# A change to a kernel

A Trainium2 kernel in raw Bass. Each change is traced through the code before it is run; then its result is given, and at the end why.

## The inputs

From the reference program:

~~~python
kernel_name = 'mk_vit_tower_cls_d4_tok_img256_r4_79922d'
~~~

The reference program's inputs, by name, type and shape:

~~~text
x: float32 [64, 128, 64, 3]
cls_tok: float32 [1, 1, 64]
L0_tok_ln0_g: float32 [192]
L0_tok_ln0_b: float32 [192]
L0_tok_ln1_g: float32 [128]
L0_tok_ln1_b: float32 [128]
L0_tok_conv1_w: float32 [128, 128, 5, 3]
L0_tok_conv1_b: float32 [128]
L0_tok_conv2_w: float32 [128, 128, 5, 2]
L0_tok_conv2_b: float32 [128]
L0_tok_conv3_w: float32 [256, 128, 5, 2]
L0_tok_conv3_b: float32 [256]
L0_tok_out_w: float32 [128, 64]
L0_tok_out_b: float32 [64]
L0_attn_W_embed: float32 [3, 192, 64]
L0_attn_b_embed: float32 [3, 192]
L0_attn_W_out: float32 [64, 192]
L0_attn_b_out: float32 [64]
L0_ffn_Wg: float32 [64, 8]
L0_ffn_bg: float32 [8]
L0_ffn_W1: float32 [8, 64, 128]
L0_ffn_b1: float32 [8, 128]
L0_ffn_W2: float32 [8, 128, 64]
L0_ffn_b2: float32 [8, 64]
L1_attn_Wq: float32 [4, 64, 64]
L1_attn_Wk: float32 [4, 64, 64]
L1_attn_Wv: float32 [4, 64, 64]
L1_attn_Wo: float32 [4, 64, 64]
L1_attn_bo: float32 [4, 64]
L1_attn_g1: float32 [4, 64]
L1_attn_b1: float32 [4, 64]
L1_attn_W1: float32 [4, 64, 256]
L1_attn_bf1: float32 [4, 256]
L1_attn_W2: float32 [4, 256, 64]
L1_attn_bf2: float32 [4, 64]
L1_attn_g2: float32 [4, 64]
L1_attn_b2: float32 [4, 64]
L1_ffn_attention_mask: float32 [8, 1, 1, 1024]
L1_ffn_wr: float32 [64, 1]
L1_ffn_br: float32 [1]
L1_ffn_w1: float32 [64, 256]
L1_ffn_b1: float32 [256]
L1_ffn_w2: float32 [256, 64]
L1_ffn_b2: float32 [64]
L2_attn_Wq: float32 [64, 64]
L2_attn_bq: float32 [64]
L2_attn_Wk: float32 [64, 64]
L2_attn_bk: float32 [64]
L2_attn_Wv: float32 [64, 64]
L2_attn_bv: float32 [64]
L2_attn_Wo: float32 [64, 64]
L2_attn_bo: float32 [64]
L2_ffn_ln1_w: float32 [64]
L2_ffn_ln2_w: float32 [64]
L2_ffn_wq: float32 [64, 64]
L2_ffn_wk: float32 [32, 64]
L2_ffn_wv: float32 [32, 64]
L2_ffn_wo: float32 [64, 64]
L2_ffn_router_w: float32 [8, 64]
L2_ffn_w1: float32 [8, 170, 64]
L2_ffn_w2: float32 [8, 64, 170]
L2_ffn_w3: float32 [8, 170, 64]
L3_attn_wq: float32 [1024, 64]
L3_attn_wkv: float32 [128, 64]
L3_attn_wo: float32 [64, 1024]
L3_attn_q_norm_w: float32 [64]
L3_attn_k_norm_w: float32 [64]
L3_ffn_gate_w: float32 [64, 8]
L3_ffn_gate_b: float32 [8]
L3_ffn_w1: float32 [8, 64, 256]
L3_ffn_b1: float32 [8, 256]
L3_ffn_w2: float32 [8, 256, 64]
L3_ffn_b2: float32 [8, 64]
~~~

## The kernel

This version passes the check below. Parts that the changes do not touch are left out, as marked.

~~~python
from contextlib import ExitStack, contextmanager
import numpy as np
import concourse.bass as bass
from concourse import mybir
F32 = mybir.dt.float32
BF16 = mybir.dt.bfloat16
ALU = mybir.AluOpType
ACT = mybir.ActivationFunctionType
AX = mybir.AxisListType.X
P = 128
D = 64
HALVES = 2
PAIRS = 32
SEQ = 129
COLS = PAIRS * SEQ
TILE = 344
TILES = COLS // TILE
CHUNK = 96
CHUNKS = COLS // CHUNK
EXPERTS = 8
BANK = 512
# ... lines 22 to 25 left out
        self.sem, self.base, self.total = handle, CREDIT, 0
    def at(self, k):
        return k + self.base
# ... lines 29 to 33 left out
class Phase:
    def __init__(self, tower, stack):
        self.tower, self.nc, self.stack = tower, tower.nc, stack
# ... lines 37 to 39 left out
    def sb(self, name, shape, dtype=F32):
        return self.stack.enter_context(self.nc.sbuf_tensor(f"{self.tag}_{name}", shape, dtype))
    def ps(self, name, shape=(P, BANK), dtype=F32):
        return self.stack.enter_context(self.nc.psum_tensor(f"{self.tag}_{name}_ps", list(shape), dtype))
    def counts(self, total):
        s = self.tower.free.pop(0)
        s.total = total
        self.used.append(s)
        return s
# ... lines 49 to 51 left out
        ph = Phase(tower, stack)
# ... lines 53 to 60 left out
        for name, shape, source in spec:
# ... lines 62 to 66 left out
def network(stack, tower, name, extra=None):
# ... lines 68 to 73 left out
def norm_phase(tower, src, dst, eps, center=True, gamma=None, beta=None, clip=None, residual=False, loads=()):
# ... lines 75 to 82 left out
        loaded = ph.counts(16 * len(loads))
# ... lines 84 to 89 left out
            def _(sp):
                for buf, name in loads:
                    sp.dma_start(buf[:], tower.dram[name]).then_inc(loaded.sem, 16)
                if loads:
                    sp.wait_ge(loaded.sem, loaded.at(16 * len(loads)))
# ... lines 95 to 137 left out
            def _(dve):
                for t in range(TILES):
                    dve.wait_ge(rooted.sem, rooted.at(t + 1))
                    if gamma is None:
                        ins = dve.tensor_tensor(dst[:, cols(t)], values(t), rstd[t % ring][:], ALU.mult)
                    else:
                        ins = dve.scalar_tensor_tensor(dst[:, cols(t)], values(t), gamma, rstd[t % ring][:],
                                                       ALU.mult, ALU.mult)
                    ins.then_inc(scaled.sem, 1)
            @block.gpsimd
            def _(pool):
                for t in range(TILES if beta is not None or clip is not None or residual else 0):
                    pool.wait_ge(scaled.sem, scaled.at(t + 1))
                    if residual:
                        pool.tensor_tensor(src[:, cols(t)], src[:, cols(t)], dst[:, cols(t)], ALU.add)
                    elif beta is not None:
                        pool.tensor_scalar(dst[:, cols(t)], dst[:, cols(t)], beta, None, ALU.add)
                    else:
                        pool.tensor_scalar(dst[:, cols(t)], dst[:, cols(t)], -clip, clip, ALU.max, ALU.min)
# ... lines 157 to 159 left out
def gate_phase(tower, x, gate, top, weighted, rows_t, unmarked=None):
# ... lines 161 to 167 left out
        shape = [CHUNK, CHUNKS, HALVES, EXPERTS]
# ... lines 169 to 192 left out
            def _(pool):
                pool.memset(wide[:], 0.0).then_inc(cleared.sem, 1)
# ... lines 195 to 211 left out
            def _(act):
                if top == 1 or weighted:
                    act.wait_ge(v.sem, v.at(5))
                    act.activation(e_x[:], e_x[:], ACT.Exp).then_inc(exped.sem, 1)
                for n, (c0, k) in enumerate(groups):
                    act.wait_ge(turned.sem, turned.at(n + 1))
                    act.activation(rows_t[:, c0 * CHUNK:(c0 + k) * CHUNK], turn_ps[n % 4][:, 0:k * CHUNK],
                                   ACT.Copy).then_inc(copied.sem, 1)
# ... lines 220 to 276 left out
def mlp_phase(tower, net, func, x, finish, load, experts=None):
# ... lines 278 to 284 left out
        y_ps = [ph.ps(f"y{u}") for u in range(2)]
# ... lines 286 to 367 left out
            def _(dve):
                for t in range(TILES):
                    u = t % 2
                    if experts:
                        dve.wait_ge(y_done.sem, y_done.at(t + 1))
                    else:
                        dve.wait_ge(down_done.sem, down_done.at((t + 1) * blocks * HALVES))
                    if finish.broadcast:
                        dve.wait_ge(aux_ready.sem, aux_ready.at(t + 1))
                    finish.vector(dve, y_ps[u][:, 0:TILE], aux_sb and aux_sb[u], cols(t), t).then_inc(
                        y_read.sem, 1)
# ... lines 379 to 387 left out
    def __init__(self, acc, bias=None):
        self.acc, self.bias = acc, bias
# ... lines 390 to 402 left out
        sizes.update(wq_turned=[P, P], wk_turned=[P, P], cos_sin=[P, 2, SEQ])
# ... lines 404 to 410 left out
def small_attention_phase(tower, src, acc, w, causal, out_bias=None):
    nc = tower.nc
    two = range(HALVES)
# ... lines 414 to 471 left out
        def first(j):
            return slice(j * SEQ, j * SEQ + P)
# ... lines 474 to 498 left out
            def _(sp):
                sp.wait_ge(last_ready.sem, last_ready.at(1))
                sp.dma_start(last_row_all[:].rearrange("a (j c) -> a j c", c=P), last_val[:]).then_inc(
                    rows_landed.sem, 16)
                if not causal:
                    sp.wait_ge(last_masked.sem, last_masked.at(1))
                for h in range(0 if causal else HEADS):
                    sp.dma_start(last_row[h:h + 1, :].rearrange("a (j c) -> a j c", c=P),
                                 last_val_head[:, h, :]).then_inc(rows_landed.sem, 16)
# ... lines 508 to 837 left out
WIDE_Q = Q_HEADS * D
BATCHES = HALVES * PAIRS
HALF_SEQ = P // 2
EARLY, LATE = 0, 1
def shared_front_phase(tower, src, w, keys_t, val, end_t, end_row, last_val_t):
    nc = tower.nc
    two = range(HALVES)
    rounds, per = 8, 4
    with phase(tower) as ph:
# ... lines 847 to 853 left out
        last = ph.sb("last", [BATCHES, WIDE_Q + D])
# ... lines 855 to 889 left out
        with nc.Block() as block:
# ... lines 891 to 997 left out
            def _(act):
# ... lines 999 to 1008 left out
                for n in range(rounds):
# ... lines 1010 to 1013 left out
                    if n == 1:
                        act.wait_ge(l_summed.sem, l_summed.at(1))
                        act.activation(last_stat[:], last_stat[:], ACT.Ln, scale=1.0 / D,
                                       bias=eps[0:BATCHES, :]).then_inc(
# ... lines 1018 to 1111 left out
def shared_main_phase(tower, src, acc, w, keys_t, val, end_t, end_row, last_val_t):
    nc = tower.nc
    two = range(HALVES)
    ring_q, ring_p, ring_o = 3, 2, 3
    with phase(tower) as ph:
# ... lines 1117 to 1134 left out
        landed = [ph.counts(32 * len(range(r, PAIRS, 3))) for r in range(3)]
# ... lines 1136 to 1173 left out
        with nc.Block() as block:
            @block.sync
            def _(sp):
                sp.dma_start(val_high[half(1), :, :], val[half(0), :, :]).then_inc(raised.sem, 16)
                for j in range(PAIRS):
                    if j >= 3:
                        sp.wait_ge(projected.sem, projected.at(2 * (j - 2)))
                    for g in two:
                        sp.dma_start(swapped[j % 3][half(g), :], src[half(1 - g), j * SEQ:j * SEQ + P]).then_inc(
                            landed[j % 3].sem, 16)
            @block.tensor
            def _(pe):
# ... lines 1186 to 1205 left out
                def turn_queries(n, c):
                    to, made = start_round((f"q{c}", n))
# ... lines 1208 to 1213 left out
                def score(n):
# ... lines 1215 to 1227 left out
                    def block_of(p, ty, i):
                        q = q_t[n % 2][half(p), ty, 2 * i:2 * i + 2, :].rearrange("p m t -> p (m t)")
                        c, wide = 4 * p + i, HALF_SEQ * (1 + ty)
                        ps = late_ps if ty == LATE else early_ps
# ... lines 1232 to 1250 left out
                def turn_late(n, c):
                    to, made = start_round((f"late{c}", n))
# ... lines 1253 to 1257 left out
                def turn_early(n):
                    to, made = start_round(("early", n))
# ... lines 1260 to 1289 left out
                def output(j):
                    to, made = start_round(("y", j))
# ... lines 1292 to 1297 left out
                def end_round(x):
                    to, made = start_round(("end", x))
# ... lines 1300 to 1346 left out
            def _(pool):
# ... lines 1348 to 1353 left out
                def norm(n):
                    r = heads(rot[n % ring_q][:])
                    pool.wait_ge(added.sem, added.at(2 * n + 2))
                    pool.wait_ge(rooted.sem, rooted.at(n + 1))
                    pool.tensor_tensor(r, r, root[n % ring_q][:, :, None].to_broadcast([P, Q_HEADS, D]),
                                       ALU.mult).then_inc(normed.sem, 1)
# ... lines 1360 to 1527 left out
def shared_attention(tower, nc, src, acc, w):
    with ExitStack() as stack:
        def keep(name, shape):
            return stack.enter_context(nc.sbuf_tensor(name, shape, F32))
# ... lines 1532 to 1539 left out
        def _(dve):
            dve.tensor_tensor(acc[:], acc[:], x[:], ALU.add)
# ... lines 1542 to 1545 left out
def linear_attention_phase(tower, hn, acc, maps, out_bias):
# ... lines 1547 to 1550 left out
    with phase(tower) as ph:
        wq, wk, wv, wo = [maps[n] for n in ("wq", "wk", "wv", "wo")]
        two, three = range(2), range(3)
# ... lines 1554 to 1565 left out
        k_ps, qt_ps, q_ps, c_ps, at_ps, y_ps = [ph.ps(n) for n in ("k", "qt", "q", "c", "at", "y")]
# ... lines 1567 to 1572 left out
        def first(t):
            return t * TRIO * SEQ
# ... lines 1575 to 1578 left out
        def slab(t, i):
            rows = -(-wide(t) // slabs[t])
            start = min(i * rows, wide(t) - rows)
            return start, rows
        def grouped(t, buf):
            rows = slab(t, 0)[1]
# ... lines 1585 to 1589 left out
        def per_group(t, buf):
            rows = slab(t, 0)[1]
# ... lines 1592 to 1595 left out
        with nc.Block() as block:
            @block.tensor
            def _(pe):
# ... lines 1599 to 1603 left out
                def queries(t):
                    if t >= 1:
                        pe.wait_ge(q_lowered.sem, q_lowered.at(t))
                    for i in range(slabs[t]):
                        start, rows = slab(t, i)
# ... lines 1609 to 1640 left out
                def turn_queries(t):
# ... lines 1642 to 1644 left out
                    for i in range(slabs[t]):
                        start, rows = slab(t, i)
# ... lines 1647 to 1683 left out
            def _(act):
# ... lines 1685 to 1700 left out
                def exp_keys(t):
# ... lines 1702 to 1705 left out
                    for j in range(pairs[t]):
                        ins = act.activation(ek[t % 2][:, j, :], k_ps[:, j * SEQ:(j + 1) * SEQ], ACT.Exp,
                                             bias=low[t % 2][:, j:j + 1], accum_out=total[t % 2][:, j:j + 1])
                    ins.then_inc(k_exped.sem, 1)
                def exp_queries(t):
                    act.wait_ge(q_lowered.sem, q_lowered.at(t + 1))
                    rows = slab(t, 0)[1]
# ... lines 1713 to 1730 left out
            def _(dve):
# ... lines 1732 to 1743 left out
                def lower_queries(t):
# ... lines 1745 to 1752 left out
                    dve.tensor_tensor(grouped(t, flat(t)), grouped(t, qt_ps), spread, ALU.subtract).then_inc(
# ... lines 1754 to 1800 left out
            def _(pool):
                for t in range(TRIOS):
                    pool.wait_ge(q_inverted.sem, q_inverted.at(t + 1))
                    _, spread = per_group(t, q_sum)
                    pool.tensor_tensor(grouped(t, flat(t)), grouped(t, flat(t)), spread, ALU.mult).then_inc(
                        q_scaled.sem, 1)
# ... lines 1807 to 1814 left out
                def _(dve):
                    xj = x[:].rearrange("p (j t) -> p j t", t=SEQ)
                    dve.tensor_tensor(xj, xj, pos[:, None, :].to_broadcast([P, PAIRS, SEQ]), ALU.add)
# ... lines 1818 to 1829 left out
class WeightedAddTo:
    def __init__(self, tower, acc, bias, weight_rows, rows, finite=False):
        self.acc, self.bias, self.weights, self.rows = acc, bias, weight_rows, rows
        self.tower, self.finite = tower, finite
    def load(self, ph):
        self.tmp = [ph.sb(f"weighted{u}", [P, TILE]) for u in range(2)]
        self.made = ph.counts(TILES)
# ... lines 1837 to 1847 left out
    def vector(self, dve, y, aux, cols, t):
        u, step = t % 2, t + 1
        tmp = self.tmp[u]
        dve.scalar_tensor_tensor(tmp[:], y, self.bias, aux[:], ALU.add,
                                 ALU.mult).then_inc(self.made.sem, 1)
        dve.wait_ge(self.made.sem, self.made.at(step))
# ... lines 1854 to 1863 left out
        dve.tensor_tensor(ends[:, 0, :], ends[:, 0, :], ends[:, 1, :], ALU.add).then_inc(self.joined.sem, 1)
        dve.wait_ge(self.joined.sem, self.joined.at(step))
# ... lines 1866 to 1869 left out
def half_ffn(tower, nc, h, x, column):
    with ExitStack() as stack:
# ... lines 1872 to 1875 left out
        rows = stack.enter_context(nc.sbuf_tensor("mod_rows", [HALVES, COLS], F32))
        with phase(tower) as ph:
# ... lines 1878 to 1882 left out
            made = ph.counts(TILES)
# ... lines 1884 to 1888 left out
            with nc.Block() as block:
                @block.sync
                def _(sp):
                    sp.wait_ge(copied.sem, copied.at(TILES))
                    for g in range(HALVES):
                        sp.dma_start(weight[PAIRS * g:PAIRS * (g + 1), :],
                                     rows[g:g + 1, :].rearrange("a (j t) -> a j t", t=SEQ)).then_inc(
# ... lines 1896 to 1902 left out
                def _(pe):
                    for n in range(TILES):
                        pe.wait_ge(copied.sem, copied.at(n - 3))
                        pe.matmul(w_ps[n % 4][0:HALVES, 0:TILE], wr[:], x[:, n * TILE:(n + 1) * TILE],
                                  start=True, stop=True).then_inc(made.sem, 1)
                @block.scalar
                def _(act):
                    for n in range(TILES):
                        act.wait_ge(made.sem, made.at(n + 1))
                        act.activation(rows[:, n * TILE:(n + 1) * TILE], w_ps[n % 4][0:HALVES, 0:TILE],
                                       ACT.Identity, bias=br[:, 0:1]).then_inc(copied.sem, 1)
# ... lines 1914 to 1939 left out
def gated_experts_phase(tower, hn, rows_t, x, acc, w):
    nc = tower.nc
    lag, ring_w, ring_x, ring_h = 2, 8, 4, 3
    two = range(HALVES)
    order = [u for pair in range(EXPERTS // 2) for u in ((2 * pair,), (2 * pair + 1,), (2 * pair, 2 * pair + 1))]
# ... lines 1945 to 1947 left out
    with phase(tower) as ph:
# ... lines 1949 to 1953 left out
        y_ps = [ph.ps(f"y{u}") for u in range(2)]
        landed = [ph.counts(32 * TILES) for _ in range(ring_w)]
# ... lines 1956 to 1969 left out
        with nc.Block() as block:
            @block.sync
            def _(sp):
# ... lines 1973 to 1975 left out
                for x in range(uses):
# ... lines 1977 to 1979 left out
                    for g in two:
                        sp.dma_start(row[x % ring_w][half(g), :], outside[g, e:e + 1, cols(t)].to_broadcast(
                            [D, TILE])).then_inc(landed[x % ring_w].sem, 16)
            @block.gpsimd
            def _(pool):
                for x in range(uses):
                    t = x // EXPERTS
                    pool.wait_ge(landed[x % ring_w].sem, landed[x % ring_w].at(32 * (x // ring_w + 1)))
                    if x >= ring_x:
                        pool.wait_ge(c_made.sem, c_made.at(HALVES * (last_of(x - ring_x) + 1)))
                    pool.tensor_tensor(weighted[x % ring_x][:], hn[:, cols(t)], row[x % ring_w][:],
                                       ALU.mult).then_inc(weigh_done.sem, 1)
# ... lines 1992 to 2032 left out
            def _(act):
                for n in range(units):
                    for g in two:
                        act.wait_ge(a_made.sem, a_made.at(HALVES * n + g + 1))
                        if n >= 2:
                            act.wait_ge(hid_ready.sem, hid_ready.at(HALVES * (n - 2) + g + 1))
                        act.activation(silu[n % 2][g][:], a_of(n, g)[:, 0:TILE], ACT.Silu).then_inc(silu_ready.sem, 1)
# ... lines 2040 to 2074 left out
def capacity_phase(tower, rows_t, scale_rows, pick):
    nc = tower.nc
    with phase(tower) as ph:
        before = ph.sb("before", [P, 1])
# ... lines 2079 to 2083 left out
        made = ph.counts(TILES)
        copied = ph.counts(TILES)
        scaled = ph.counts(TILES)
        with nc.Block() as block:
# ... lines 2088 to 2104 left out
            def _(pe):
                pe.wait_ge(v.sem, v.at(5))
                for n in range(TILES):
                    pe.wait_ge(scaled.sem, scaled.at(n - 1))
                    at = slice(n * TILE, (n + 1) * TILE)
                    pe.matmul(kept_ps[n % 2][0:HALVES, 0:TILE], pick[:, 0, :], count[:, at],
                              start=True, stop=True)
                    pe.matmul(prob_ps[n % 2][0:HALVES, 0:TILE], pick[:, 1, :], rows_t[:, at],
                              start=True, stop=True).then_inc(made.sem, 1)
            @block.scalar
            def _(act):
                for n in range(TILES):
                    act.wait_ge(made.sem, made.at(n + 1))
                    act.wait_ge(scaled.sem, scaled.at(n - 1))
                    act.activation(kept[n % 2][:], kept_ps[n % 2][0:HALVES, 0:TILE],
                                   ACT.Copy).then_inc(copied.sem, 1)
def capacity_ffn(tower, nc, h, x):
    with ExitStack() as stack:
# ... lines 2123 to 2131 left out
        mlp_phase(tower, net, ACT.Relu, x, finish, finish.load, Experts(rows_t, unmarked, 2))
JOINTS = 64
TAPS_H = 5
ROWS_PADDED = JOINTS + TAPS_H - 1
TOKENS_IN = SEQ - 1
def tokenizer_phase(tower, h, column):
    nc, two, three = tower.nc, range(2), range(3)
    widths = (192, 192, 128, 128)
    with phase(tower) as ph:
# ... lines 2141 to 2151 stand in the diff
        moments = [ph.sb(f"moments{k}", [P, HALVES, 2]) for k in range(4)]
        rstd = [ph.sb(f"rstd{k}", [P, HALVES]) for k in range(4)]
# ... lines 2154 to 2173 stand in the diff
                        sp.wait_ge(centered[0].sem, centered[0].at(t - 2))
                    sp.wait_ge(landed.sem, landed.at(16 * t))
# ... lines 2176 to 2221 stand in the diff
                    for g in range(HALVES):
                        mm = pe.matmul(y_ps[t % 2][:, 256:384], ow[:, g, :], turned_s[t % 2][:, g, :],
                                       start=g == 0, stop=g == 1)
                    mm.then_inc(y_made.sem, 1)
                for s in range(PAIRS + 3):
                    if s < PAIRS:
                        first(s)
                    if s >= 3:
                        turn(s - 3)
                    if 1 <= s < PAIRS + 1:
                        second(s - 1)
                    if s >= 3:
# ... lines 2234 to 2239 stand in the diff
                def inverse(k, t):
                    scalar.wait_ge(measured[k].sem, measured[k].at(t + 1))
                    scalar.activation(rstd[k][:], moments[k][:, :, 1], ACT.Ln, bias=tower.eps[1e-5]).then_inc(
# ... lines 2243 to 2268 stand in the diff
                    scalar.wait_ge(turned.sem, turned.at(t + 1))
                    if t >= 2:
                        scalar.wait_ge(y_made.sem, y_made.at(t - 1))
                    scalar.activation(turned_s[t % 2][:], y_ps[t % 2][:, 0:256].rearrange("p (g n) -> p g n", g=2),
                                      ACT.Copy).then_inc(turned_copied.sem, 1)
                def write(t):
                    scalar.wait_ge(y_made.sem, y_made.at(t + 1))
                    scalar.activation(h[:, t * SEQ + 1:(t + 1) * SEQ], y_ps[t % 2][:, 256:384],
# ... lines 2277 to 2291 stand in the diff
                    if 1 <= s < PAIRS + 1:
# ... lines 2293 to 2305 stand in the diff
                    dve.wait_ge(counted[k].sem, counted[k].at(t + 1))
                    dve.memset(held[:], 0.0)
# ... lines 2308 to 2320 stand in the diff
                    both = lambda m: table[:, m:m + 1, :].to_broadcast([P, HALVES, n])
                    dve.tensor_tensor(scaled_by[k][:], normed[k][:], both(0), ALU.mult).then_inc(scaled[k].sem, 1)
                    dve.wait_ge(scaled[k].sem, scaled[k].at(t + 1))
# ... lines 2324 to 2347 stand in the diff
FOLDED = 2 * P + 1
def thirds_weights(stack, tower):
    return Held(stack, tower, "thirds", [
        ("fold", [P, WIDE_HEADS, SLICES, FOLDED], "L0_fold"), ("bias", [P, WIDE_HEADS, SLICES, D], "L0_bias")])
def thirds_fold_phase(tower, w, maps, v_bias):
    nc = tower.nc
    with phase(tower) as ph:
        map_ps = [ph.ps(f"map{n}") for n in range(WIDE_HEADS)]
        bias_ps = ph.ps("bias")
        folded, spread = ph.counts(WIDE_HEADS), ph.counts(1)
        with nc.Block() as block:
            @block.tensor
            def _(pe):
# ... lines 2361 to 2365 left out
                for i in range(WIDE_HEADS):
                    for x in range(2):
                        n = (2 * i + x) % WIDE_HEADS
                        for c in range(SLICES):
                            mm = pe.matmul(bias_ps[D * x:D * x + D, i * P:(i + 1) * P], w["bias"][:, n, c, :],
# ... lines 2371 to 2373 left out
            def _(act):
                for n in range(WIDE_HEADS):
                    act.wait_ge(folded.sem, folded.at(n + 1))
                    act.activation(maps[:, n, :], map_ps[n][:, 0:FOLDED], ACT.Copy)
            @block.vector
            def _(dve):
                dve.wait_ge(spread.sem, spread.at(1))
                dve.tensor_copy(v_bias[:].rearrange("p i n -> p (i n)"), bias_ps[:, 0:WIDE_HEADS * P])
def thirds_attention_phase(tower, h, xn, maps, v_bias, out_bias):
    nc, heads = tower.nc, WIDE_HEADS
    two, three = range(2), range(3)
    steps, slots = PAIRS // 2, 2 * heads
    wide = slots * THIRD
    with phase(tower) as ph:
# ... lines 2388 to 2395 left out
        y_ps = [ph.ps(f"y{x}") for x in two]
# ... lines 2397 to 2411 left out
        with nc.Block() as block:
# ... lines 2413 to 2479 left out
            def _(act):
                def add_bias(t):
# ... lines 2482 to 2485 left out
                    for n in range(heads):
                        ins = act.activation(by_head[:, :, n, :], z_ps[:, n * 2 * THIRD:(n + 1) * 2 * THIRD]
                                             .rearrange("p (j k) -> p j k", j=2), ACT.Identity,
                                             bias=maps[:, n, 2 * P:2 * P + 1])
# ... lines 2490 to 2493 left out
                def copy_turned(t):
# ... lines 2495 to 2497 left out
                    act.activation(prob_t[t % 2][:], t_ps[:, 0:heads * P].rearrange("p (i k) -> p i k", k=P),
                                   ACT.Copy).then_inc(turned_read.sem, 1)
# ... lines 2500 to 2507 left out
            def _(dve):
                def lower(t):
# ... lines 2510 to 2516 left out
                    dve.tensor_tensor(weighed(t), scores(t), by_slot(peak[t % 2]), ALU.subtract).then_inc(
# ... lines 2518 to 2531 left out
                def add(t):
                    dve.wait_ge(y_made.sem, y_made.at(t + 1))
                    to = h[:, 2 * t * SEQ:2 * (t + 1) * SEQ].rearrange("p (i x k) -> p x i k", x=2, k=THIRD)
# ... lines 2535 to 2549 left out
            def _(pool):
                for r in two:
                    pool.memset(z_s[r][:, wide:wide + D], 0.0)
                for r in three:
                    ins = pool.memset(prob[r][:], 0.0)
                ins.then_inc(padded.sem, 1)
                for t in range(steps):
                    pool.wait_ge(inverted.sem, inverted.at(t + 1))
                    pool.tensor_tensor(weighed(t), weighed(t), by_slot(total[t % 2]), ALU.mult).then_inc(
                        scaled.sem, 1)
# ... lines 2560 to 2567 left out
    for h, at in enumerate(q_at):
# ... lines 2569 to 2572 left out
    stack = lambda w: np.stack([diag(w[:, h]) for h in range(heads)], 1)
# ... lines 2574 to 2581 left out
        at = slice(k * P, (k + 1) * P)
# ... lines 2583 to 2586 left out
def lay_out_layers(a, t, f):
    two = lambda v: np.concatenate([v, v])
# ... lines 2589 to 2622 left out
    order = np.concatenate([np.arange(0, D, 2), np.arange(1, D, 2)])
    wq = f("L3_attn_wq").T.reshape(D, Q_HEADS, D)[:, :, order].reshape(D, WIDE_Q)
    wkv = f("L3_attn_wkv").T
    a["L3a_wq"], a["L3a_wkv"] = two(wq), two(np.concatenate([wkv[:, order], wkv[:, D:]], 1))
    a["L3a_norm_w"] = np.broadcast_to(np.stack([f("L3_attn_k_norm_w"), f("L3_attn_q_norm_w")])[:, order], (P, 2, D))
# ... lines 2628 to 2631 left out
    a["L3a_turn"], a["L3a_turn_last"] = turn[:P], np.broadcast_to(turn[P], (BATCHES, 2, D))
    wo = f("L3_attn_wo").reshape(D, 4, 2, 2, D)
    a["L3a_wo"] = wo.transpose(2, 4, 3, 1, 0).reshape(P, MS, D)
    a["L3a_wo_end"] = wo.transpose(3, 4, 1, 2, 0).reshape(P, MS, D)
# ... lines 2636 to 2638 left out
    w1, w3, w2 = f("L2_ffn_w1"), f("L2_ffn_w3"), f("L2_ffn_w2")
    ups, rests = [], []
    for w in (w1, w3):
# ... lines 2642 to 2647 left out
    a["L2m_w1_rest"], a["L2m_w3_rest"] = rests[0].reshape(P, EXPERTS // 2, P), rests[1]
# ... lines 2649 to 2651 left out
    rest = rest.reshape(EXPERTS // 2, P, D)
    lower = [m for k in range(EXPERTS // 2) for m in (down[2 * k, :P], down[2 * k + 1, :P], rest[k])]
    a["L2m_w2"] = np.stack(lower, 1)
    pick = np.zeros((P, 2, HALVES))
    for g in range(HALVES):
        pick[D * g:D * g + 8, 0, g] = 1.0
        pick[D * g + 8:D * g + 16, 1, g] = 1.0
    a["L3_pick"] = pick
    tap = lambda w: f(w).transpose(1, 2, 3, 0).reshape(P, -1, f(w).shape[0])
# ... lines 2661 to 2670 stand in the diff
        [diag(we[n, D * c:D * c + D]), diag(columns[:, D * c:D * c + D].T),
         np.tile(be[n, D * c:D * c + D], HALVES)[:, None]], 1) for c in range(3)], 1) for n in range(3)], 1)
    a["L0_bias"] = np.stack([np.stack([np.broadcast_to(np.tile(be[n, D * c:D * c + D], HALVES)[:, None], (P, D))
                                       for c in range(3)], 1) for n in range(3)], 1)
SEMAPHORES = 64
def tower_program(nc, dram, out, stages):
    with ExitStack() as stack:
        handles = [nc.alloc_semaphore(name=f"signal{n}") for n in range(SEMAPHORES)]
        tower = Tower(nc, dram, handles)
        def keep(name, shape, dtype=F32):
            return stack.enter_context(nc.sbuf_tensor(name, shape, dtype))
        h = keep("h", [P, COLS])
        xn = keep("xn", [P, COLS])
        tower.ident, tower.center, tower.average = [keep(n, [P, P]) for n in ("ident", "center", "average")]
        tower.rank8 = keep("rank8", [P, EXPERTS])
        tower.head_blocks = keep("head_blocks", [P, D])
        tower.spread2 = keep("spread2", [HALVES, P])
        tower.later = keep("later", [P, SEQ], BF16)
        tower.place2, tower.later2 = keep("place2", [P, P], BF16), keep("later2", [P, P], BF16)
        tower.place = keep("place", [P, P], BF16)
        tower.ones = keep("ones", [P, P], BF16)
        tower.banish = keep("banish", [P, EXPERTS, P], BF16)
        columns = keep("columns", [P, len(COLUMNS)])
        eps_cols = keep("eps_cols", [P, 3])
        tower.eps = {1e-5: eps_cols[:, 0:1], 1e-6: eps_cols[:, 1:2], 1.1920929e-07: eps_cols[:, 2:3]}
        def column(name):
            n = COLUMNS.index(name)
            return columns[:, n:n + 1]
        early = stack.enter_context(ExitStack())
        wide = [early.enter_context(nc.sbuf_tensor(f"wide_{n}", shape, F32)) for n, shape in (
            ("later", [P, SEQ]), ("place", [P, P]), ("banish", [P, EXPERTS, P]), ("place2", [P, P]),
            ("later2", [P, P]))]
        loaded = nc.alloc_semaphore(name="constants_loaded")
        stored = nc.alloc_semaphore(name="output_stored")
        with nc.Block() as block:
            @block.sync
            def _(sp):
                consts = [(tower.ident, "ident"), (tower.center, "center"), (tower.average, "average"),
# ... lines 2709 to 2713 left out
                for buf, name in consts:
                    sp.dma_start(buf[:], dram[name]).then_inc(loaded, 16)
                for s in handles:
                    sp.sem_inc(s, CREDIT)
                sp.wait_ge(loaded, 16 * len(consts))
            @block.gpsimd
            def _(pool):
                pool.memset(tower.ones[:], 1.0)
                for n, eps in enumerate((1e-5, 1e-6, 1.1920929e-07)):
                    pool.memset(eps_cols[:, n:n + 1], eps)
        with nc.Block() as block:
            @block.vector
            def _(dve):
                for narrow, of in zip((tower.later, tower.place, tower.banish, tower.place2, tower.later2), wide):
                    dve.tensor_copy(narrow[:], of[:])
# ... lines 2729 to 2731 left out
        if "L0_attn" in stages:
            with ExitStack() as held:
                maps = held.enter_context(nc.sbuf_tensor("thirds_maps", [P, WIDE_HEADS, FOLDED], F32))
# ... lines 2735 to 2769 left out
            def _(sp):
                sp.dma_start(out, h[:]).then_inc(stored, 16)
                sp.wait_ge(stored, 16)
# ... lines 2773 to 2784 left out
def lay_out(t):
    f = lambda name: np.asarray(t[name])
    two = lambda v: np.concatenate([v, v])
# ... lines 2788 to 2810 left out
    for p, w1, b1, w2, b2 in (("L0", "L0_ffn_W1", "L0_ffn_b1", "L0_ffn_W2", "L0_ffn_b2"),
                              ("L3", "L3_ffn_w1", "L3_ffn_b1", "L3_ffn_w2", "L3_ffn_b2")):
        w1, b1, w2, b2 = f(w1), f(b1), f(w2), f(b2)
# ... lines 2814 to 2840 left out
~~~

## The check

Each version is built for the chip and then run in the instruction-level simulator with its race detector on. The run must end, and the outputs must be finite and agree with the reference within bounds. A version can fail by a data race, a semaphore race, a deadlock, NaN or inf, wrong values, a read of memory that it has not written, or a refusal by the build. The simulator fills memory that was never written with NaN and refuses most reads of bytes that still belong to an earlier tile.

## Change 1, to the kernel above

~~~diff
--- before.py
+++ after.py
@@ -2141,11 +2141,17 @@
         c1w, c2w = ph.sb("c1w", [P, 15, P]), ph.sb("c2w", [P, 10, P])
         c3w, ow = ph.sb("c3w", [P, 10, 2, P]), ph.sb("ow", [P, HALVES, P])
         ln0 = ph.sb("ln0", [P, 2, 192])
-        ln1 = ph.sb("ln1", [P, 2, 128])
-        tables = (ln0, ln0, ln1, ln1)
+        ln1, ln1_planes = ph.sb("ln1", [P, 2, 128]), ph.sb("ln1_planes", [P, 2, 128])
+        tables = (ln0, ln0, ln1_planes, ln1)
+        c1_less = ph.sb("c1_less", [P, 2, TAPS_H, P])
+        c2_sum = ph.sb("c2_sum", [P, TAPS_H, P])
         x_in = [ph.sb(f"x{r}", [P, HALVES, 192]) for r in three]
+        conv_in = [[ph.sb(f"in{k}{r}", [P, n, HALVES, JOINTS]) for r in two] for k, n in enumerate((4, 3, 2))]
+        side_less = [ph.sb(f"side_less{r}", [P, 2, HALVES, JOINTS]) for r in two]
+        common = [[ph.sb(f"common{k}{r}", [P, HALVES, JOINTS]) for r in two] for k in (1, 2)]
+        joined = [[ph.sb(f"joined{k}{r}", [P, 2, HALVES, JOINTS]) for r in two] for k in (1, 2)]
         act = [[ph.sb(f"act{k}{r}", [P, HALVES, widths[k]]) for r in two] for k in (1, 2, 3)]
-        ready_s = [[ph.sb(f"ready{k}{r}", [P, HALVES, widths[k]]) for r in two] for k in range(4)]
+        last = [ph.sb(f"last{r}", [P, HALVES, 128]) for r in two]
         normed = [ph.sb(f"normed{k}", [P, HALVES, widths[k]]) for k in range(4)]
         scaled_by = [ph.sb(f"scaled{k}", [P, HALVES, widths[k]]) for k in range(4)]
         stats = [ph.sb(f"stats{k}", [P, HALVES, 6]) for k in range(4)]
@@ -2154,20 +2160,25 @@
         turned_s = [ph.sb(f"turned{r}", [P, HALVES, 128]) for r in two]
         held = ph.sb("held", [P, 1])
         c1_ps, c2_ps, c3_ps, y_ps = [[ph.ps(f"{n}{r}") for r in two] for n in ("c1", "c2", "c3", "y")]
-        loaded, landed = ph.counts(16 * 6), ph.counts(16 * PAIRS)
+        loaded, landed = ph.counts(16 * 7), ph.counts(16 * PAIRS)
+        derived = ph.counts(1)
         conv1, conv2, conv3, relu1, relu2, relu3 = [ph.counts(PAIRS) for _ in range(6)]
+        paired, lessened = ph.counts(PAIRS), ph.counts(PAIRS)
+        common_read, joined_made = [[ph.counts(PAIRS) for _ in two] for _ in two]
         counted, measured, logged, rooted, centered, scaled, ready = [
             [ph.counts(PAIRS) for _ in range(4)] for _ in range(7)]
         turned, turned_copied, y_made, y_written = [ph.counts(PAIRS) for _ in range(4)]
-        def joints(buf, width):
-            return buf.rearrange("p g (j w) -> p g j w", w=width)
+        def planes(ap):
+            return ap.rearrange("p g (w j) -> p w g j", j=JOINTS)
+        def bank(ps, n):
+            return ps[:, 0:n * P].rearrange("p (w g j) -> p w g j", g=HALVES, j=JOINTS)
         with nc.Block() as block:
             @block.sync
             def _(sp):
                 for t in range(2):
                     sp.dma_start(x_in[t][:], tower.dram["tok_x"][t]).then_inc(landed.sem, 16)
                 for buf, name in ((ln0, "tok_ln0"), (c1w, "tok_c1w"), (c2w, "tok_c2w"), (ln1, "tok_ln1"),
-                                  (c3w, "tok_c3w"), (ow, "tok_ow")):
+                                  (ln1_planes, "tok_ln1_planes"), (c3w, "tok_c3w"), (ow, "tok_ow")):
                     sp.dma_start(buf[:], tower.dram[name]).then_inc(loaded.sem, 16)
                 for t in range(2, PAIRS):
                     if t >= 3:
@@ -2176,46 +2187,56 @@
                     sp.dma_start(x_in[t % 3][:], tower.dram["tok_x"][t]).then_inc(landed.sem, 16)
             @block.tensor
             def _(pe):
-                pe.wait_ge(loaded.sem, loaded.at(96))
-                def taps(to, src, weights, width_in, width_out, reach, side):
-                    order = sorted(((kh, kw) for kh in range(TAPS_H) for kw in range(reach)),
-                                   key=lambda tap: (tap[0] != 2, tap[1] != side))
-                    for n, (kh, kw) in enumerate(order):
-                        j0, j1 = max(0, 2 - kh), min(JOINTS, JOINTS + 2 - kh)
-                        w0, w1 = max(0, side - kw), min(width_out, width_in + side - kw)
-                        mm = pe.matmul(to[:, :, j0:j1, w0:w1], weights(kh * reach + kw),
-                                       src[:, :, j0 + kh - 2:j1 + kh - 2, w0 + kw - side:w1 + kw - side],
-                                       start=n == 0, stop=n == len(order) - 1)
-                    return mm
+                pe.wait_ge(loaded.sem, loaded.at(112))
+                pe.wait_ge(derived.sem, derived.at(1))
+                order = (2, 0, 1, 3, 4)
+                def rows(kh):
+                    j0, j1 = max(0, 2 - kh), min(JOINTS, JOINTS + 2 - kh)
+                    return slice(j0, j1), slice(j0 + kh - 2, j1 + kh - 2)
+                def tap(to, weights, src, kh, start, stop):
+                    out_rows, in_rows = rows(kh)
+                    return pe.matmul(to[:, :, :, out_rows], weights, src[:, :, :, in_rows], start=start, stop=stop)
                 def first(t):
-                    pe.wait_ge(ready[0].sem, ready[0].at(t + 1))
+                    pe.wait_ge(paired.sem, paired.at(t + 1))
                     if t >= 2:
                         pe.wait_ge(relu1.sem, relu1.at(t - 1))
-                    to = c1_ps[t % 2][:, 0:384].rearrange("p (g j w) -> p g j w", g=2, w=3)
-                    taps(to, joints(ready_s[0][t % 2][:], 3), lambda k: c1w[:, k, :], 3, 3, 3, 1).then_inc(
-                        conv1.sem, 1)
+                        pe.wait_ge(joined_made[0].sem, joined_made[0].at(t - 1))
+                    to, x = bank(c1_ps[t % 2], 4), conv_in[0][t % 2]
+                    for n, kh in enumerate(order):
+                        tap(to[:, 2:4], c1w[:, 3 * kh + 1, :], x[:, 2:4], kh, n == 0, False)
+                        tap(to[:, 0:1], c1_less[:, 1, kh, :], x[:, 1:2], kh, False, False)
+                        tap(to[:, 1:2], c1_less[:, 0, kh, :], x[:, 0:1], kh, False, False)
+                        tap(to[:, 1:2], c1w[:, 3 * kh + 2, :], x[:, 2:3], kh, False, False)
+                        mm = tap(to[:, 2:3], c1w[:, 3 * kh, :], x[:, 1:2], kh, False, n == TAPS_H - 1)
+                    mm.then_inc(conv1.sem, 1)
                 def second(t):
-                    pe.wait_ge(ready[1].sem, ready[1].at(t + 1))
+                    pe.wait_ge(lessened.sem, lessened.at(t + 1))
                     if t >= 2:
-                        pe.wait_ge(relu2.sem, relu2.at(t - 1))
-                    to = c2_ps[t % 2][:, 0:256].rearrange("p (g j w) -> p g j w", g=2, w=2)
-                    taps(to, joints(ready_s[1][t % 2][:], 3), lambda k: c2w[:, k, :], 3, 2, 2, 0).then_inc(
-                        conv2.sem, 1)
+                        pe.wait_ge(joined_made[1].sem, joined_made[1].at(t - 1))
+                    to, x, side = bank(c2_ps[t % 2], 3), conv_in[1][t % 2], side_less[t % 2]
+                    for n, kh in enumerate(order):
+                        tap(to[:, 2:3], c2_sum[:, kh, :], x[:, 1:2], kh, n == 0, False)
+                        for w in two:
+                            mm = tap(to[:, w:w + 1], c2w[:, 2 * kh + w, :], side[:, w:w + 1], kh, False,
+                                     n == TAPS_H - 1 and w == 1)
+                    mm.then_inc(conv2.sem, 1)
                 def third(t):
                     pe.wait_ge(ready[2].sem, ready[2].at(t + 1))
                     if t >= 2:
                         pe.wait_ge(relu3.sem, relu3.at(t - 1))
+                    to, x = bank(c3_ps[t % 2], 2), conv_in[2][t % 2]
                     for part in two:
-                        to = c3_ps[t % 2][:, part * P:part * P + P].rearrange("p (g j w) -> p g j w", g=2, w=1)
-                        mm = taps(to, joints(ready_s[2][t % 2][:], 2), lambda k: c3w[:, k, part, :], 2, 1, 2, 0)
+                        for n, kh in enumerate(order):
+                            for w in two:
+                                mm = tap(to[:, part:part + 1], c3w[:, 2 * kh + w, part, :], x[:, w:w + 1], kh,
+                                         n == 0 and w == 0, n == TAPS_H - 1 and w == 1)
                     mm.then_inc(conv3.sem, 1)
                 def turn(t):
                     pe.wait_ge(ready[3].sem, ready[3].at(t + 1))
                     if t >= 2:
                         pe.wait_ge(y_written.sem, y_written.at(t - 1))
                     for g in range(HALVES):
-                        mm = pe.transpose(y_ps[t % 2][:, g * P:(g + 1) * P], ready_s[3][t % 2][:, g, :],
-                                          tower.ident[:])
+                        mm = pe.transpose(y_ps[t % 2][:, g * P:(g + 1) * P], last[t % 2][:, g, :], tower.ident[:])
                     mm.then_inc(turned.sem, 1)
                 def project(t):
                     pe.wait_ge(turned_copied.sem, turned_copied.at(t + 1))
@@ -2234,6 +2255,23 @@
                         project(s - 3)
                     if 2 <= s < PAIRS + 2:
                         third(s - 2)
+            @block.gpsimd
+            def _(pool):
+                for s in range(PAIRS + 1):
+                    if s < PAIRS:
+                        x = conv_in[0][s % 2]
+                        pool.wait_ge(ready[0].sem, ready[0].at(s + 1))
+                        pool.tensor_tensor(x[:, 3, :, :], x[:, 0, :, :], x[:, 1, :, :], ALU.add).then_inc(paired.sem, 1)
+                    if s >= 1:
+                        t = s - 1
+                        x = conv_in[1][t % 2]
+                        pool.wait_ge(ready[1].sem, ready[1].at(t + 1))
+                        if t >= 2:
+                            pool.wait_ge(conv2.sem, conv2.at(t - 1))
+                        for w in two:
+                            ins = pool.tensor_tensor(side_less[t % 2][:, w, :, :], x[:, 2 * w, :, :], x[:, 1, :, :],
+                                                     ALU.subtract)
+                        ins.then_inc(lessened.sem, 1)
             @block.scalar
             def _(scalar):
                 scalar.preload_act_table_set("natural_log_exp_and_others")
@@ -2243,26 +2281,35 @@
                         logged[k].sem, 1)
                     scalar.wait_ge(logged[k].sem, logged[k].at(t + 1))
                     scalar.activation(rstd[k][:], rstd[k][:], ACT.Exp, scale=-0.5).then_inc(rooted[k].sem, 1)
+                def share(k, t):
+                    made, ps, plane = ((conv1, c1_ps, 3), (conv2, c2_ps, 2))[k]
+                    scalar.wait_ge(made.sem, made.at(t + 1))
+                    if t >= 2:
+                        scalar.wait_ge(joined_made[k].sem, joined_made[k].at(t - 1))
+                    scalar.activation(common[k][t % 2][:], bank(ps[t % 2], plane + 1)[:, plane, :, :],
+                                      ACT.Copy).then_inc(common_read[k].sem, 1)
                 def first(t):
-                    scalar.wait_ge(conv1.sem, conv1.at(t + 1))
+                    to = planes(act[0][t % 2][:])
                     if t >= 2:
                         scalar.wait_ge(centered[1].sem, centered[1].at(t - 1))
-                    scalar.activation(act[0][t % 2][:], c1_ps[t % 2][:, 0:384].rearrange("p (g n) -> p g n", g=2),
-                                      ACT.Relu, bias=column("tok_c1b")).then_inc(relu1.sem, 1)
+                    scalar.activation(to[:, 2, :, :], bank(c1_ps[t % 2], 3)[:, 2, :, :], ACT.Relu,
+                                      bias=column("tok_c1b"))
+                    scalar.wait_ge(joined_made[0].sem, joined_made[0].at(t + 1))
+                    scalar.activation(to[:, 0:2, :, :], joined[0][t % 2][:], ACT.Relu,
+                                      bias=column("tok_c1b")).then_inc(relu1.sem, 1)
                 def second(t):
-                    scalar.wait_ge(conv2.sem, conv2.at(t + 1))
                     if t >= 2:
                         scalar.wait_ge(centered[2].sem, centered[2].at(t - 1))
-                    scalar.activation(act[1][t % 2][:], c2_ps[t % 2][:, 0:256].rearrange("p (g n) -> p g n", g=2),
-                                      ACT.Relu, bias=column("tok_c2b")).then_inc(relu2.sem, 1)
+                    scalar.wait_ge(joined_made[1].sem, joined_made[1].at(t + 1))
+                    scalar.activation(planes(act[1][t % 2][:]), joined[1][t % 2][:], ACT.Relu,
+                                      bias=column("tok_c2b")).then_inc(relu2.sem, 1)
                 def third(t):
                     scalar.wait_ge(conv3.sem, conv3.at(t + 1))
                     if t >= 2:
                         scalar.wait_ge(centered[3].sem, centered[3].at(t - 1))
                     for part in two:
                         ins = scalar.activation(act[2][t % 2][:, :, part * 64:part * 64 + 64],
-                                                c3_ps[t % 2][:, part * 128:part * 128 + 128]
-                                                .rearrange("p (g n) -> p g n", g=2),
+                                                bank(c3_ps[t % 2], 2)[:, part, :, :],
                                                 ACT.Relu, bias=column(f"tok_c3b{part}"))
                     ins.then_inc(relu3.sem, 1)
                 def copy_turned(t):
@@ -2277,15 +2324,19 @@
                                       ACT.Identity, bias=column("tok_out_b")).then_inc(y_written.sem, 1)
                 inverse(0, 0)
                 for s in range(PAIRS + 3):
+                    if s >= 3:
+                        inverse(3, s - 3)
                     if s + 1 < PAIRS:
                         inverse(0, s + 1)
                     if s < PAIRS:
+                        share(0, s)
                         first(s)
                     if s >= 3:
                         copy_turned(s - 3)
                     if s < PAIRS:
                         inverse(1, s)
                     if 1 <= s < PAIRS + 1:
+                        share(1, s - 1)
                         second(s - 1)
                     if s >= 3:
                         write(s - 3)
@@ -2293,13 +2344,18 @@
                         inverse(2, s - 1)
                     if 2 <= s < PAIRS + 2:
                         third(s - 2)
-                        inverse(3, s - 2)
             @block.vector
             def _(dve):
                 dve.tensor_copy(h[:].rearrange("p (j t) -> p j t", t=SEQ)[:, :, 0],
                                 column("cls").to_broadcast([P, PAIRS]))
-                def norm(k, t, src):
-                    n, table = widths[k], tables[k]
+                dve.wait_ge(loaded.sem, loaded.at(112))
+                by_tap = c1w[:].rearrange("p (h w) n -> p w h n", w=3)
+                for side in two:
+                    dve.tensor_tensor(c1_less[:, side, :, :], by_tap[:, 2 * side, :, :], by_tap[:, 1, :, :],
+                                      ALU.subtract)
+                by_tap = c2w[:].rearrange("p (h w) n -> p w h n", w=2)
+                dve.tensor_tensor(c2_sum[:], by_tap[:, 0, :, :], by_tap[:, 1, :, :], ALU.add).then_inc(derived.sem, 1)
+                def measure(k, t, src):
                     for g in range(HALVES):
                         ins = dve.bn_stats(stats[k][:, g, :], src[:, g, :])
                     ins.then_inc(counted[k].sem, 1)
@@ -2308,13 +2364,13 @@
                     for g in range(HALVES):
                         ins = dve.bn_aggr(moments[k][:, g, :], stats[k][:, g, :])
                     ins.then_inc(measured[k].sem, 1)
+                def apply(k, t, src):
+                    n, table = widths[k], tables[k]
                     dve.wait_ge(rooted[k].sem, rooted[k].at(t + 1))
                     for g in range(HALVES):
                         ins = dve.tensor_scalar(normed[k][:, g, :], src[:, g, :], moments[k][:, g, 0:1],
                                                 rstd[k][:, g:g + 1], ALU.subtract, ALU.mult)
                     ins.then_inc(centered[k].sem, 1)
-                    if k == 0 and t == 0:
-                        dve.wait_ge(loaded.sem, loaded.at(96))
                     dve.wait_ge(centered[k].sem, centered[k].at(t + 1))
                     if t >= 1:
                         dve.wait_ge(ready[k].sem, ready[k].at(t))
@@ -2324,24 +2380,47 @@
                     if t >= 2:
                         user = (conv1, conv2, conv3, turned)[k]
                         dve.wait_ge(user.sem, user.at(t - 1))
-                    dve.tensor_tensor(ready_s[k][t % 2][:], scaled_by[k][:], both(1), ALU.add).then_inc(
-                        ready[k].sem, 1)
+                    if k == 3:
+                        ins = dve.tensor_tensor(last[t % 2][:], scaled_by[k][:], both(1), ALU.add)
+                    else:
+                        ins = dve.tensor_tensor(conv_in[k][t % 2][:, 0:n // JOINTS, :, :], planes(scaled_by[k][:]),
+                                                planes(both(1)), ALU.add)
+                    ins.then_inc(ready[k].sem, 1)
+                def join(k, t):
+                    ps = (c1_ps, c2_ps)[k]
+                    relu = (relu1, relu2)[k]
+                    dve.wait_ge(common_read[k].sem, common_read[k].at(t + 1))
+                    if t >= 2:
+                        dve.wait_ge(relu.sem, relu.at(t - 1))
+                    dve.tensor_tensor(joined[k][t % 2][:], bank(ps[t % 2], 2), common[k][t % 2][:, None, :, :]
+                                      .to_broadcast([P, 2, HALVES, JOINTS]), ALU.add).then_inc(joined_made[k].sem, 1)
                 def inputs(t):
                     dve.wait_ge(landed.sem, landed.at(16 * max(t + 1, 2)))
-                    norm(0, t, x_in[t % 3])
+                    measure(0, t, x_in[t % 3])
                 inputs(0)
-                for s in range(PAIRS + 2):
+                apply(0, 0, x_in[0])
+                for s in range(PAIRS + 3):
+                    if s >= 3:
+                        dve.wait_ge(relu3.sem, relu3.at(s - 2))
+                        measure(3, s - 3, act[2][(s - 3) % 2])
                     if s + 1 < PAIRS:
                         inputs(s + 1)
+                    if s >= 3:
+                        apply(3, s - 3, act[2][(s - 3) % 2])
+                    if s + 1 < PAIRS:
+                        apply(0, s + 1, x_in[(s + 1) % 3])
                     if s < PAIRS:
+                        join(0, s)
                         dve.wait_ge(relu1.sem, relu1.at(s + 1))
-                        norm(1, s, act[0][s % 2])
+                        measure(1, s, act[0][s % 2])
+                    if 1 <= s < PAIRS + 1:
+                        join(1, s - 1)
+                    if s < PAIRS:
+                        apply(1, s, act[0][s % 2])
                     if 1 <= s < PAIRS + 1:
                         dve.wait_ge(relu2.sem, relu2.at(s))
-                        norm(2, s - 1, act[1][(s - 1) % 2])
-                    if s >= 2:
-                        dve.wait_ge(relu3.sem, relu3.at(s - 1))
-                        norm(3, s - 2, act[2][(s - 2) % 2])
+                        measure(2, s - 1, act[1][(s - 1) % 2])
+                        apply(2, s - 1, act[1][(s - 1) % 2])
 THIRD = SEQ // 3
 WIDE_HEADS = 3
 SLICES = 3
@@ -2661,10 +2740,11 @@
     a["tok_c1w"], a["tok_c2w"] = tap("L0_tok_conv1_w"), tap("L0_tok_conv2_w")
     a["tok_c3w"] = tap("L0_tok_conv3_w").reshape(P, 10, 2, P)
     a["tok_ow"] = np.stack([into_half(f("L0_tok_out_w"), g) for g in range(HALVES)], 1)
-    for n in range(2):
-        both = np.stack([f(f"L0_tok_ln{n}_g"), f(f"L0_tok_ln{n}_b")])
-        a[f"tok_ln{n}"] = np.broadcast_to(both, (P,) + both.shape)
-    a["tok_x"] = f("x").reshape(HALVES, PAIRS, P, 192).transpose(1, 2, 0, 3)
+    by_plane = lambda v: np.swapaxes(v.reshape(v.shape[:-1] + (JOINTS, -1)), -1, -2).reshape(v.shape)
+    for name, n, order in (("ln0", 0, by_plane), ("ln1", 1, lambda v: v), ("ln1_planes", 1, by_plane)):
+        both = order(np.stack([f(f"L0_tok_ln{n}_g"), f(f"L0_tok_ln{n}_b")]))
+        a[f"tok_{name}"] = np.broadcast_to(both, (P,) + both.shape)
+    a["tok_x"] = by_plane(f("x").reshape(HALVES, PAIRS, P, 192)).transpose(1, 2, 0, 3)
     we, be = f("L0_attn_W_embed"), f("L0_attn_b_embed")
     columns = f("L0_attn_W_out")
     a["L0_fold"] = np.stack([np.stack([np.concatenate(
~~~

### Trace

1. Hunks, in order.
- 2141: adds `ln1_planes`, `c1_less`, `c2_sum`, `conv_in[0..2]` (4, 3, 2 planes), `side_less`, `common`, `joined`, `last`; `ready_s` goes.
- 2154: `loaded` totals 112; new counters `derived`, `paired`, `lessened`, `common_read[2]`, `joined_made[2]`; views `planes`, `bank`; a seventh weight DMA.
- 2176: PE `first`, `second`, `third` are rebuilt on planes; `c1_ps` uses 512 columns, `c2_ps` 384, `c3_ps` 256; `turn` reads `last`.
- 2234: new GpSimd block writes `conv_in[0][:, 3]` and `side_less`.
- 2243: ScalarE `share`; `first` and `second` read `joined`.
- 2277, 2293: `inverse(3)` moves to the top of trip s; VectorE derives weights; `norm` splits into `measure` and `apply`.
- 2308, 2324: `apply` writes planes; `join` reads PSUM; new loop order.
- 2661: host layout `by_plane`.

2. Counters. Old count: 2 + 6 + 28 + 4 = 40. New: 40 + 1 + 2 + 4 = 47, below `SEMAPHORES = 64`. Seven weight DMAs give 7 × 16 = 112, the value both `loaded.at(112)` waits use. `landed` is unchanged: t = 0 and 1 are met only at 32, and later DMAs follow `landed.at(16 * t)`.

3. Arithmetic of conv1. Planes of x: x0, x1, x2, and plane 3 = x0 + x1. With weights W0, W1, W2 per kh, `c1_less[0]` = W0 − W1 and `c1_less[1]` = W2 − W1. PSUM plane 3 = W1(x0 + x1). Plane 2 = W1·x2 + W0·x1, the padded output 2. Plane 0 = (W2 − W1)x1, plus plane 3 gives W1·x0 + W2·x1. Plane 1 = (W0 − W1)x0 + W2·x2, plus plane 3 gives W0·x0 + W1·x1 + W2·x2. All three agree with the old `taps`.

4. Conv2. `side_less` = (x0 − x1, x2 − x1), plane 2 = (W0 + W1)x1. Output 0 = W0·x0 + W1·x1; output 1 = W1·x2 + W0·x1. Both are right. The tables follow the layout: `ln0` and `ln1_planes` are plane-ordered for k = 0, 1, 2, and k = 3 keeps channel-half order with `ln1`.

5. Written-bits. Only the first tap of `first` has `start`, onto planes 2:4. The Trainium skill, "PSUM — Partial Sum Buffer", says that flag clears the bits of the whole bank, and that later matmuls overwrite where the bit is clear. Planes 0 and 1 are first written at kh = 2, where `rows` gives 0:64, so every column is overwritten before any add. `second` behaves alike. In `third`, part 1 starts only after part 0 has issued its last tap; clearing bits leaves part 0's data intact. 4 × 128 = 512 columns fit one bank.

6. Deadlock, first trips. VectorE: derive, `inputs(0)`, `apply(0,0)` meets `inverse(0,0)`, then `ready[0]` = 1. GpSimd raises `paired` = 1, PE `first(0)` raises `conv1` = 1. ScalarE runs `inverse(0,1)`, fed by `inputs(1)`, then `share(0,0)`, then `first(0)` waits `joined_made[0]` ≥ 1, which `join(0,0)` gives after `apply(0,1)`. `measure(1,0)`, `inverse(1,0)`, `apply(1,0)` follow.

7. Middle trip s = 5. VectorE `measure(3,2)` needs `relu3` ≥ 3 from ScalarE `third(2)` in trip 4; that needs PE `third(2)`, fed by `apply(2,2)` of trip 3. `apply(3,2)` feeds PE `turn(2)`, ahead of which PE `first(5)` needs `paired` ≥ 6 from `apply(0,5)` of trip 4. `join(1,4)` needs `share(1,4)`, behind `copy_turned(2)` and `inverse(1,5)`, both fed earlier in VectorE's trip. PE `second(4)` needs `lessened` ≥ 5 from `apply(1,4)` of trip 4. Last trips: GpSimd ends at s = 32 with t = 31; VectorE and ScalarE end at s = 34 with index 31. No cycle appears.

8. SBUF reuse. GpSimd writes `conv_in[0][s % 2][:, 3]` after `ready[0]` ≥ s + 1, and that increment followed `conv1.at(s - 1)` in `apply`, so PE's read two trips back is done. `apply` overwrites planes that GpSimd read; `conv1`/`conv2` follow `paired`/`lessened`, which closes it. `common` is guarded by `joined_made.at(t - 1)`, `joined` by `relu.at(t - 1)`, `side_less` by `conv2.at(t - 1)`. `rstd[3]` is rewritten after `measured[3]`, issued behind the previous `apply(3)`, which waited on `centered[3]`. Every new buffer has its writer before its reader.

9. `c2_ps`. ScalarE reads plane 2 in `share(1,t)` and signals `common_read[1]` on that instruction; `join(1,t)` waits for it; ScalarE `second` reads only SBUF. PE returns after `joined_made[1].at(t - 1)`. The three engines take the bank in turn.

10. `c1_ps`, t = 0. ScalarE issues `share(0,0)`: a copy of plane 3 with `.then_inc(common_read[k].sem, 1)`. The next ScalarE instruction, with no wait at t = 0, is `scalar.activation(to[:, 2, :, :], bank(c1_ps[t % 2], 3)[:, 2, :, :], ACT.Relu, ...)`, columns 256:384 of the bank. VectorE passes `dve.wait_ge(common_read[k].sem, ...at(t + 1))` and reads `bank(ps[t % 2], 2)`, columns 0:256 of the same bank, all 128 partitions. Does any line order these two reads? `common_read` fires on the copy, which precedes the Relu. The Relu carries no increment. `scalar.wait_ge(joined_made[0]...)` stands after the Relu, so it holds only the second activation. `join`'s other wait, `relu.at(t - 1)`, concerns trip t − 2. Nothing orders them, and the increment releases both engines at the same moment. The same PSUM page states that two different engines on one bank and quadrant collide, a ScalarE read against a VectorE read included, also at disjoint columns, with wrong data returned. This is an unordered bank conflict in every trip, first at t = 0.

11. Legality. `join` takes one PSUM input and one SBUF input. GpSimd touches SBUF only. The taps' outputs and moving operands have three free dimensions, as before. SBUF growth is roughly 17.5 KiB per partition in this phase; the total cannot be formed from the printed lines.

12. Weighing. Arithmetic, written-bits, counters and SBUF reuse close, and no wait cycle was found. The one open fault is step 10: ScalarE's Relu on plane 2 and VectorE's `join(0, t)` share `c1_ps[t % 2]` with no order on any schedule. The bytes are disjoint and both accesses are reads, so a check going by address alone could let it through. The forecast is failure by a PSUM bank conflict at the first `join`.

Verdict before the run: it fails with a data race (chance of passing: 30 in 100).

### Result

The version failed with a data race.

~~~text
PsumBankConflict: PSUM bank conflict (core 0): DVE READ(p0_c10_ps) and the earlier Activation READ(p0_c10_ps) both use PSUM bank 0, partitions 0-31, and nothing orders them: the earlier instruction is Activation instruction #6 and engine DVE is only synchronized with Activation instructions through #5.
Prior Instruction I-2835 : ACT Activation out=[dt.float32@p0_act10_set+128:[[384, 128], [192, 2], [1, 64]]] in=[dt.float32@p0_c10_ps_set+256:[[512, 128], [1, 128]], dt.float32@columns_set+31:[[35, 128], [1, 1]], 1, 0] func=ActivationFunctionType.Relu 
Current Instruction I-4066 : DVE TensorTensor wait:S[signal11]>=9 out=[dt.float32@p0_joined10_set:[[256, 128], [1, 256]]] in=[dt.float32@p0_c10_ps_set:[[512, 128], [1, 256]], dt.float32@p0_common10_set:[[128, 128], [0, 2], [1, 128]]] op=AluOpType.add  update:S[signal13]++1
~~~

## Trying a fix

Step 10 found this fault. Activation I-2835, #6, is the `Relu` on `c10_ps` columns 256:384; DVE I-4066 is `join(0, 0)` on columns 0:256. `common_read` covers only #5, the `share` copy. Waiting for `joined_made[0]` before the plane 2 `Relu` supplies the missing order.

~~~diff
--- before.py
+++ after.py
@@ -2293,7 +2293,7 @@
                     if t >= 2:
                         scalar.wait_ge(centered[1].sem, centered[1].at(t - 1))
+                    scalar.wait_ge(joined_made[0].sem, joined_made[0].at(t + 1))
                     scalar.activation(to[:, 2, :, :], bank(c1_ps[t % 2], 3)[:, 2, :, :], ACT.Relu,
                                       bias=column("tok_c1b"))
-                    scalar.wait_ge(joined_made[0].sem, joined_made[0].at(t + 1))
                     scalar.activation(to[:, 0:2, :, :], joined[0][t % 2][:], ACT.Relu,
                                       bias=column("tok_c1b")).then_inc(relu1.sem, 1)
~~~

The bank now passes from the `share` copy to `join` and then to the plane 2 `Relu`; PE returns after `relu1`. `join(0, t)` waits for `common_read` and `relu1` of trip t - 2, never this `Relu`, so no cycle arises, and no count or space changes. `c2_ps` already has this order. What remains is a hidden fault, such as rounding from the weight differences moving a later gate choice; that risk is moderate. Chance of passing: 80 in 100.

The patched version passed the check.

The run confirms that the moved wait clears the conflict and that no second fault stops the check; the patched version was not run on a chip. It cures the fault. Given up is the chance for the plane 2 `Relu` to run before `join`. "`c2_ps` already has this order" holds only for the copy and then `join`: ScalarE's `second` reads `joined`, not that bank. The moderate rounding risk did not show.

## Why change 1 failed

The deciding rule is in the message and in the Trainium skill, "PSUM — Partial Sum Buffer", which agree: two engines may not access one bank and quadrant at once, two reads at disjoint columns included. The page reports an error status and wrong data for colliding readers, so on a chip the failing version could give both whenever the reads overlap. Before the change only ScalarE read this bank, between `conv1` and `relu1`.

The trace in hindsight. The forecast was right, and step 10 decided it. The doubt in step 12, that "a check going by address alone could let it through", is settled: the check goes by bank and partitions, reads included. Step 2's "below `SEMAPHORES = 64`" rested on left-out lines about how counters are handed out, and step 11 left the SBUF total open; the build accepted both. Steps 3 to 9 cover code that the patched version keeps, apart from the moved wait. One phrase of step 10 is false: the increment of `common_read` does not release both engines. It releases VectorE alone; ScalarE's `Relu` does not wait for it and is simply next in ScalarE's queue. That does not change the finding that nothing orders the two reads. The trace named no second fault.

To carry over. When a change has two of TensorE, ScalarE and VectorE use one PSUM bank in the same 32-partition quadrant, list every read and write of it per engine. Check that, within one Block, each access of one engine is ordered against each access of the other: it either comes no later than the compute instruction or drain whose increment the other engine waits on before its access, or itself waits for the other's access, directly or through a third engine. Disjoint columns and read-only access do not exempt the pair; different quadrants do.
